# A change to a kernel

A Trainium2 kernel in raw Bass. Each change is traced through the code before it is run; then its result is given, and at the end why.

## The inputs

The reference program's inputs, by name, type and shape:

~~~text
x: float32 [2, 128, 128]
ctx_1024: float32 [2, 2048, 128]
mask_BxSxS2_bk0: bool [2, 128, 2048]
L0_xattn_Wq: float32 [128, 1024]
L0_xattn_Wkv: float32 [128, 2048]
L0_xattn_Wo: float32 [1024, 128]
L0_xattn_bo: float32 [128]
L0_attn_W_DQ: float32 [128, 32]
L0_attn_W_UQ: float32 [32, 128]
L0_attn_W_QR: float32 [32, 64]
L0_attn_W_DKV: float32 [128, 32]
L0_attn_W_UK: float32 [32, 128]
L0_attn_W_UV: float32 [32, 128]
L0_attn_W_KR: float32 [128, 4]
L0_attn_W_O: float32 [128, 128]
L0_ffn_Wr: float32 [128, 8]
L0_ffn_br: float32 [8]
L0_ffn_W1: float32 [8, 128, 512]
L0_ffn_W2: float32 [8, 512, 128]
L1_xattn_Wq: float32 [128, 128]
L1_xattn_Wkv: float32 [256, 128]
L1_xattn_Wo: float32 [128, 128]
L1_xattn_nbias: float32 [1]
L1_attn_W_q: float32 [128, 128]
L1_attn_W_k: float32 [128, 128]
L1_attn_W_v: float32 [128, 128]
L1_attn_b_q: float32 [128]
L1_attn_b_k: float32 [128]
L1_attn_b_v: float32 [128]
L1_ffn_gate_w: float32 [16, 128]
L1_ffn_expert_bias: float32 [16]
L1_ffn_w_gate: float32 [16, 128, 128]
L1_ffn_w_up: float32 [16, 128, 128]
L1_ffn_w_down: float32 [16, 128, 128]
L1_ffn_shared_gate_w: float32 [128, 128]
L1_ffn_shared_up_w: float32 [128, 128]
L1_ffn_shared_down_w: float32 [128, 128]
~~~

## The kernel

This version passes the check below. Parts that the changes do not touch are left out, as marked.

~~~python
from contextlib import ExitStack
import math
import numpy as np
import concourse.bass as bass
from concourse import mybir
F32 = mybir.dt.float32
F32R = mybir.dt.float32r
I32 = mybir.dt.int32
U8 = mybir.dt.uint8
ALU = mybir.AluOpType
ACT = mybir.ActivationFunctionType
AX = mybir.AxisListType
P = 128
B = 2
S = 128
T = B * S
D = 128
CTX = 2048
NBLK = CTX // P
H = 16
DH = 64
QUAD = 4
NQ = B * H // QUAD
CH = CTX // 512
SCALE0 = DH ** -0.5
LAT = 32
DC = D // H
DR = DC // 2
HR = 32
CLIP = 80.0
SCALE_MLA = 1.0 / math.sqrt(DC + DR)
E0 = 8
FF = 512
NF = FF // P
DA = D // H
SCALE1 = 1.0 / math.sqrt(DA)
BIG = 1.0e38
TINY = 1e-32
SCALE_SA = 1.0 / math.sqrt(D)
E1 = 16
TOPK = 8
ROUTE_SCALE = 2.826
EPS = 1e-5
RSQRT_SEED = 0x5F3759DF
FILLS = (3, 5, 4, 4)
WARM = 8
INPUTS = {
# ... lines 48 to 59 left out
    def __init__(self, nc, start, end):
        self.nc, self.at, self.end = nc, start, end
    def take(self, name, shape, dt=F32):
        size = int(np.prod(shape[1:])) * (1 if dt == U8 else 4)
        t = self.nc.alloc_sbuf_tensor_at(name, list(shape), dt, offset=self.at)
        self.at += -(-size // 32) * 32
        assert self.at <= self.end, (name, self.at - self.end)
        return t
def build(nc, ins, out):
    with ExitStack() as ctx:
        def sem(name):
            return ctx.enter_context(nc.semaphore(name))
        def bc(ap, axis, n):
            ap = ap.unsqueeze(axis)
            shape = list(ap.shape)
            shape[axis] = n
            return ap.to_broadcast(shape)
        start = -(-nc.sbuf_base // 32) * 32
        end = nc.sbuf_usable_end
        A = Arena(nc, start, end)
# ... lines 80 to 110 left out
        A = Arena(nc, stage, end)
# ... lines 112 to 119 left out
        ctx_hi = A.take("ctx_hi", (P, B * NBLK, D), F32R)
        ctx_lo = A.take("ctx_lo", (P, B * NBLK, D), F32R)
        pT_at = A.at
        pT_hi = A.take("pT_hi", (P, 3, 512), F32R)
        pT_lo = A.take("pT_lo", (P, 3, 512), F32R)
        u_sb = A.take("u_sb", (P, 512))
        A = Arena(nc, probs_at + QUAD * CTX * 4, qk_at)
        ctx_raw1 = A.take("ctx_raw1", (P, 2, CTX))
        wq0 = A.take("wq0_sb", (P, H * DH))
        wk0_t = A.take("wk0_t_sb", (P, H, D))
        q0T = A.take("q0T", (P, 2, 2, T))
        ctxT_raw0 = Arena(nc, pT_at, end).take("ctxT_raw0", (P, CTX))
        ctx_raw0 = Arena(nc, attn0_at, stage).take("ctx_raw0", (P, CTX))
        A = Arena(nc, stage, probs_at)
        w1 = A.take("w1_sb", (P, E0, FF))
        w2 = A.take("w2_sb", (P, NF, E0, D))
        A = Arena(nc, stage, probs_at)
# ... lines 137 to 141 left out
        A = Arena(nc, probs_at, qk_at)
# ... lines 143 to 158 left out
        A = Arena(nc, qr_at, kr_at)
        oTm = A.take("oTm", (P, B, 4, S))
        A = Arena(nc, ropet_at, qk_at)
        attn_m = A.take("attn_m", (P, B, H, DC))
        attn_mT = A.take("attn_mT", (P, T))
        A = Arena(nc, probs_at, qk_at)
        kstack = A.take("kstack", (P, 4, B * CTX), F32R)
        A = Arena(nc, probs_at, qk_at)
# ... lines 167 to 182 left out
        A = Arena(nc, qk_at, ctx_at)
        ctxT_raw2 = A.take("ctxT_raw2", (P, B * CTX))
        cap = A.take("cap", (P, B * NBLK, S))
        A = Arena(nc, qk_at, ctx_at)
        xm = A.take("xm", (P, B, E0, S))
        g0 = A.take("g0", (P, NF, T))
        yw = A.take("yw", (P, E0, D))
        A = Arena(nc, qk_at, ctx_at)
        qbd = A.take("qbd", (P, B, 4, 4, S), F32R)
        A = Arena(nc, ctx_at, end)
        k1_hi = A.take("k1_hi", (P, B * CTX), F32R)
        k1_lo = A.take("k1_lo", (P, B * CTX), F32R)
        v1_at = A.at
        v1 = A.take("v1", (P, B * NBLK, H, DA + 1))
        k1_raw = Arena(nc, v1_at, end).take("k1_raw", (P, B * CTX))
        A = Arena(nc, ctx_at, end)
# ... lines 199 to 204 left out
        A = Arena(nc, attn0_at, attn0_at + B * H * DH * 4)
# ... lines 206 to 212 left out
        A = Arena(nc, attn0_at + B * H * DH * 4, wo0_at)
# ... lines 214 to 216 left out
        wkvo1 = A.take("wkvo1_sb", (P, 3, D))
        mask_sb = Arena(nc, wo0_at, stage).take("mask_sb", (P, B * NBLK, S), U8)
        ps = ctx.enter_context(nc.psum_tensor("ps", [P, 8, 512], F32))
        load = {n: sem("ld_" + n) for n in (
# ... lines 221 to 223 left out
        chain = sem("dve_chain")
        q0_psum, q0_sb = sem("q0_psum"), sem("q0_sb")
        qk_psum, qk_hi_done, qk_lo_done = sem("qk_psum"), sem("qk_hi_done"), sem("qk_lo_done")
        splitT_hi, splitT_lo = sem("splitT_hi"), sem("splitT_lo")
        split_hi, split_lo = sem("split_hi"), sem("split_lo")
        scored, maxed, exped = sem("scored"), sem("maxed"), sem("exped")
        turned, hi_done, lo_done, pv_done = sem("turned"), sem("hi_done"), sem("lo_done"), sem("pv_done")
        u_copied, o_psum, o_copied = sem("u_copied"), sem("o_psum"), sem("o_copied")
        a0_turned, a0T_act, a0T_dve, proj0 = sem("a0_turned"), sem("a0T_act"), sem("a0T_dve"), sem("proj0")
# ... lines 233 to 242 left out
        rt_psum, rt_z, rt_e, diag_done = sem("rt_psum"), sem("rt_z"), sem("rt_e"), sem("diag_done")
        xm_psum, xm_act, xm_dve = sem("xm_psum"), sem("xm_act"), sem("xm_dve")
        h0_psum, g0_done, y0_psum = sem("h0_psum"), sem("g0_done"), sem("y0_psum")
        kv_psum, kv_act, k1_split = sem("kv_psum"), sem("kv_act"), sem("k1_split")
        q1s_done, qbd_pool = sem("q1s_done"), sem("qbd_pool")
        cap_big, cap_done = sem("cap_big"), sem("cap_done")
        q1_psum, q1_done, qbd_done = sem("q1_psum"), sem("q1_done"), sem("qbd_done")
        s1_psum, w1_done, sq_done, pv1_done = sem("s1_psum"), sem("w1_done"), sem("sq_done"), sem("pv1_done")
        keep_done, relu_done, kept, sq_pool = sem("keep_done"), sem("relu_done"), sem("kept"), sem("sq_pool")
        warm, acc_zero, o1_copied = sem("warm"), sem("acc_zero"), sem("o1_copied")
        o1_turned, o1_norm, o1_turned2, o1_T, o1_proj = (sem("o1_turned"), sem("o1_norm"), sem("o1_turned2"),
                                                         sem("o1_T"), sem("o1_proj"))
        sa_psum, sa_qk, sa_v, sa_score, sa_max, sa_exp, sa_turned, sa_T, sa_out = (
            sem("sa_psum"), sem("sa_qk"), sem("sa_v"), sem("sa_score"), sem("sa_max"), sem("sa_exp"),
            sem("sa_turned"), sem("sa_T"), sem("sa_out"))
        gt_psum, gt_z, gt_e = sem("gt_psum"), sem("gt_z"), sem("gt_e")
        gu_psum, silu_done, h1_done, y1_psum = sem("gu_psum"), sem("silu_done"), sem("h1_done"), sem("y1_psum")
        y1_added, stored = sem("y1_added"), sem("stored")
        def qk_pair(t, n):
            return t[:, 2 * n:2 * n + 2, :, :].rearrange("p h b s -> p (h b s)")
        def ctx_chunk(i):
            part, c = i // 4, i % 4
            b, nat = part // 2, part % 2
            cols = slice(c * 512, (c + 1) * 512)
            raw = (ctxT_raw0, ctx_raw0)[nat][:, cols] if b == 0 else ctx_raw1[:, nat, cols]
            if nat:
                rows = slice(b * NBLK + 4 * c, b * NBLK + 4 * c + 4)
                hi_t, lo_t = (t[:, rows, :].rearrange("p k d -> p (k d)") for t in (ctx_hi, ctx_lo))
            else:
                hi_t, lo_t = (t[:, b * CTX + c * 512:b * CTX + (c + 1) * 512] for t in (ctxT_hi, ctxT_lo))
            return hi_t, lo_t, raw, load[("ctxT0", "ctx0", "ctxT1", "ctx1")[part]]
        def place_q(engine, j):
            rows = slice(HR * j, HR * j + HR)
            view = "p g (b s) -> p b g s"
            return engine.tensor_tensor(qbd_m[rows, :, :, j, :], qr[rows, :, :].rearrange(view, b=B),
                                        ropet[rows, :, :].rearrange(view, b=B), ALU.add)
        def spread_q(engine, c):
            b, g = c // 4, c % 4
            return engine.tensor_tensor(qbd[:, b, g, :, :], bc(q1s[:, g, b * S:(b + 1) * S], 1, 4),
                                        bc(headsel[:], 2, S), ALU.mult)
        NHS = B * H
        NB0 = NQ * NBLK
        UNITS = NBLK // 2
        COMBOS = B * 4
        NU = COMBOS * UNITS
        NKV = B * CTX // 512
        EP = (E1 + 2) // 2
        def c_of(m):
            return m // UNITS
        def is_first(m):
            return m % UNITS == 0
        def nth(m):
            return m - m // UNITS
        block = ctx.enter_context(nc.Block())
        @block.sync
        def _(sp):
            def get(dst, name, s, src=None):
                sp.dma_start(dst, ins[name] if src is None else src).then_inc(load[s], 16)
            get(x[:], "x_tok", "x")
            get(ident[:], "ident", "x")
            get(wq0[:, 0:2 * P], "wq0", "wqk0", ins["wq0"][:, 0:2 * P])
            get(wk0_t[:, 0:QUAD, :], "wk0_t", "wqk0", ins["wk0_t"][:, 0:QUAD, :])
            get(ctxT_raw0[:], "ctx_t", "ctxT0", ins["ctx_t"][:, 0:CTX])
            get(wq0[:, 2 * P:], "wq0", "wqk1", ins["wq0"][:, 2 * P:])
            get(wk0_t[:, QUAD:, :], "wk0_t", "wqk1", ins["wk0_t"][:, QUAD:, :])
            get(ctx_raw0[:], "ctx_nat", "ctx0", ins["ctx_nat"][:, 0:NBLK, :].rearrange("p k d -> p (k d)"))
            get(ctx_raw1[:, 0, :], "ctx_t", "ctxT1", ins["ctx_t"][:, CTX:])
            get(ctx_raw1[:, 1, :], "ctx_nat", "ctx1", ins["ctx_nat"][:, NBLK:, :].rearrange("p k d -> p (k d)"))
            get(wv0[:], "wv0", "vo0")
            get(wo0[:], "wo0", "vo0")
# ... lines 313 to 321 left out
            get(w2[:], "w2", "w2")
            sp.wait_ge(turned, NB0)
            get(wq_mla[:], "wq_mla", "mla")
            sp.wait_ge(o_psum, NQ)
# ... lines 326 to 334 left out
            for t in range(4):
                part = k1_lo if t % 2 else k1_hi
                for g in range(4):
                    sp.dma_start(kstack[32 * t:32 * t + 32, g, :].bitcast(F32),
# ... lines 339 to 348 left out
            get(below[:], "below", "sa")
            sp.wait_ge(y1_added, E1 + 1)
            sp.dma_start(out.rearrange("b s d -> s b d"), x[:]).then_inc(stored, 16)
            sp.wait_ge(stored, 16)
        @block.tensor
        def _(pe):
            mm = nc.tensor.matmul
            def turn_xn(layer):
                pe.wait_ge(xn_ready, layer + 1)
                for b in range(B):
                    last = nc.tensor.transpose(ps[:, 5, b * S:(b + 1) * S], xn[:, b, :], ident[:])
                last.then_inc(xnT_psum, 1)
                pe.wait_ge(xnT_ready, layer + 1)
            pe.wait_ge(warm, 1)
            for _ in range(WARM):
                mm(ps[:, 0, 0:T], zeros[:, 0:P], zeros[:], start=True, stop=True)
            pe.wait_ge(load["x"], 32)
            turn_xn(0)
            def make_qk(i):
                pe.wait_ge(load[f"wqk{min(i, 1)}"], 32)
                for t in range(2):
                    last = mm(ps[:, 4, t * T:(t + 1) * T], wq0[:, (2 * i + t) * P:(2 * i + t + 1) * P], xnT[:],
                              start=True, stop=True)
                last.then_inc(q0_psum, 1)
                pe.wait_ge(q0_sb, i + 1)
                if i:
                    pe.wait_ge(qk_lo_done, 2 * i)
                for j in range(QUAD):
                    last = mm(ps[:, 6 + j // 2, (j % 2) * T:(j % 2 + 1) * T], wk0_t[:, 4 * i + j, :],
                              q0T[:, i % 2, j // 2, :], start=True, stop=True)
                    if j % 2:
                        last.then_inc(qk_psum, 1)
            def scores(hs, c):
                b, h = hs // H, hs % H
                if hs >= 1:
                    pe.wait_ge(exped, 2 * (hs - 1) + c // 2 + 1)
                if hs == 0:
                    pe.wait_ge(splitT_lo, c + 1)
                if hs == H:
                    pe.wait_ge(split_lo, 4 + c + 1)
                cols = slice(b * CTX + c * 512, b * CTX + (c + 1) * 512)
                mm(ps[:, c, :], qk_hi[:, h, b, :], ctxT_hi[:, cols], start=True, stop=False)
                mm(ps[:, c, :], qk_lo[:, h, b, :], ctxT_hi[:, cols], start=False, stop=False)
                last = mm(ps[:, c, :], qk_hi[:, h, b, :], ctxT_lo[:, cols], start=False, stop=True)
                if c % 2:
                    last.then_inc(scored, 1)
            def turn_probs(n):
                q, k = n // NBLK, n % NBLK
                if k == 0:
                    pe.wait_ge(exped, 2 * QUAD * (q + 1))
                if n >= 2:
                    pe.wait_ge(lo_done, n - 1)
                for j in range(QUAD):
                    last = nc.tensor.transpose(ps[:, 4 + n % 2, j * S:(j + 1) * S],
                                               probs[:, q % 2, j, k * P:(k + 1) * P], ident[:])
                last.then_inc(turned, 1)
            def weigh_ctx(n):
                q, k = n // NBLK, n % NBLK
                row = (q // QUAD) * NBLK + k
                if k == 0 and q >= 2:
                    pe.wait_ge(o_copied, q - 1)
                if q % QUAD == 0 and k % 4 == 0:
                    pe.wait_ge(split_lo, (0, 8)[q // QUAD] + k // 4 + 1)
                pe.wait_ge(lo_done, n + 1)
                acc = ps[:, 6 + q % 2, :]
                mm(acc, ctx_hi[:, row, :], pT_hi[:, n % 3, :], start=(k == 0), stop=False)
                mm(acc, ctx_hi[:, row, :], pT_lo[:, n % 3, :], start=False, stop=False)
                mm(acc, ctx_lo[:, row, :], pT_hi[:, n % 3, :], start=False,
                   stop=(k == NBLK - 1)).then_inc(pv_done, 1)
            def project_v(q):
                pe.wait_ge(u_copied, q + 1)
                if q == 0:
                    pe.wait_ge(load["vo0"], 32)
                for j in range(QUAD):
                    h = (q % QUAD) * QUAD + j // 2 * 2
                    last = mm(ps[:, 6 + q % 2, j * P:(j + 1) * P], u_sb[:, j * S:(j + 1) * S],
                              wv0[:, h * DH:(h + 2) * DH], start=True, stop=True)
                last.then_inc(o_psum, 1)
            make_qk(0)
            for step in range(NHS + QUAD):
                n0 = (step - QUAD) * QUAD
                if step < H and step % 2 == 0:
                    pe.wait_ge(qk_lo_done, step // 2 + 1)
                for slot in range(4):
                    if step < NHS and slot < 2:
                        scores(step, 2 * slot)
                        scores(step, 2 * slot + 1)
                    if n0 >= 0:
                        n = n0 + slot
                        if n >= 2:
                            weigh_ctx(n - 2)
                        if n >= 2 + NBLK and (n - 2) % NBLK == 2:
                            project_v((n - 2) // NBLK - 1)
                        turn_probs(n)
                if step < 3:
                    make_qk(step + 1)
            weigh_ctx(NB0 - 2)
            weigh_ctx(NB0 - 1)
            project_v(NQ - 1)
            pe.wait_ge(o_copied, NQ)
            for b in range(B):
                for t in range(H // 2):
                    last = nc.tensor.transpose(ps[:, 2 * b + t // 4, (t % 4) * S:(t % 4 + 1) * S],
                                               attn0[:, b, t * P:(t + 1) * P], ident[:])
            last.then_inc(a0_turned, 1)
            for b in range(B):
                pe.wait_ge((a0T_act, a0T_dve)[b], 1)
                for t in range(H // 2):
                    last = mm(ps[:, 4, b * D:(b + 1) * D], attn0T[:, b, t, :], wo0[:, t, :],
                              start=(t == 0), stop=(t == H // 2 - 1))
            last.then_inc(proj0, 1)
            made = [0]
            def fill(count):
                for n in range(made[0], made[0] + count):
# ... lines 463 to 468 left out
                    if n < NKV:
                        last = mm(ps[:, 6 + n % 2, :], wkvo1[:, 0, :], ctxT_raw2[:, i * 512:(i + 1) * 512],
                                  start=True, stop=True)
                    else:
                        for r in range(4):
                            at = (4 * i + r) * P
                            last = mm(ps[:, 6 + n % 2, r * P:(r + 1) * P], ctxT_raw2[:, at:at + P],
                                      wkvo1[:, 1, :], start=True, stop=True)
                    last.then_inc(kv_psum, 1)
                made[0] += count
            fill(FILLS[0])
            turn_xn(1)
            pe.wait_ge(load["small"], 16 * N_SMALL)
            mm(ps[:, 5, T:2 * T], w_lat[:], xnT[:], start=True, stop=True).then_inc(lat_psum, 1)
            pe.wait_ge(lat_copied, 1)
            pe.wait_ge(load["mla"], 32)
            mm(ps[:, 4, 0:T], wk_mla[:, 4, :], lat_sb[:], start=True, stop=True)
            for g in range(4):
                last = mm(ps[:, g // 2, (g % 2) * T:(g % 2 + 1) * T], wk_mla[:, g, :], lat_sb[:],
                          start=True, stop=True)
            last.then_inc(k_psum, 1)
            for g in range(4):
                last = mm(ps[:, 2 + g // 2, (g % 2) * T:(g % 2 + 1) * T], wq_mla[:, 0, g, :], lat_sb[:],
                          start=True, stop=True)
            last.then_inc(q_psum, 1)
            for b in range(B):
                last = mm(ps[:, 5, b * D:(b + 1) * D], lat_sb[:, b * S:(b + 1) * S], wuv[:],
                          start=True, stop=True)
            last.then_inc(vm_psum, 1)
            pe.wait_ge(kc_read, 1)
            for g in range(4):
                last = mm(ps[:, g // 2, (g % 2) * T:(g % 2 + 1) * T], wq_mla[:, 1, g, :], lat_sb[:],
                          start=True, stop=True)
            last.then_inc(qsw_psum, 1)
            fill(FILLS[1])
# ... lines 504 to 506 left out
            for b in range(B):
                for g in range(4):
                    if b and g % 2 == 0:
                        pe.wait_ge(ms_clip, g // 2 + 1)
                    last = mm(ps[:, g, :], kr[:, g, b * S:(b + 1) * S],
                              qbd_m[:, b, g, :, :].rearrange("p j s -> p (j s)"), start=True, stop=True)
                    if g % 2:
                        last.then_inc(ms_psum, 1)
            pe.wait_ge(vm_done, 1)
            for b in range(B):
                for g in range(4):
                    if g % 2 == 0:
                        pe.wait_ge(ms_masked, 2 * b + g // 2 + 1)
                    for j in range(4):
                        last = mm(ps[HR * j:HR * j + HR, 4 + b, g * S:(g + 1) * S], vx[:, b, 4 * g + j, :],
                                  pm[:, b, g, j, :], start=True, stop=True)
                last.then_inc(mo_psum, 1)
            for b in range(B):
# ... lines 525 to 527 left out
                for g in range(4):
                    last = nc.tensor.transpose(ps[:, b, g * P:(g + 1) * P], oTm[:, b, g, :], ident[:])
                last.then_inc(mo_turned, 1)
            for b in range(B):
                pe.wait_ge(mo_norm, b + 1)
                last = nc.tensor.transpose(ps[:, 2, b * S:(b + 1) * S],
                                           attn_m[:, b, :, :].rearrange("p h d -> p (h d)"), ident[:])
            last.then_inc(mo_turned2, 1)
            pe.wait_ge(mo_T2, 1)
            for b in range(B):
                last = mm(ps[:, 3, b * D:(b + 1) * D], attn_mT[:, b * S:(b + 1) * S], wo_mla[:],
                          start=True, stop=True)
            last.then_inc(mo_proj, 1)
            fill(FILLS[2])
            turn_xn(2)
            for b in range(B):
                last = mm(ps[:, 4, b * E0:(b + 1) * E0], xnT[:, b * S:(b + 1) * S], wr_sb[:],
                          start=True, stop=True)
            last.then_inc(rt_psum, 1)
            fill(FILLS[3])
            assert made[0] == 2 * NKV
            pe.wait_ge(diag_done, 1)
            for b in range(B):
                for eh in range(2):
                    mm(ps[:, 2 * b + eh, :], xn[:, b, :],
                       diag[:, b, 4 * eh:4 * eh + 4, :].rearrange("p e s -> p (e s)"),
                       start=True, stop=True).then_inc(xm_psum, 1)
            pe.wait_ge(load["w1"], 16)
            pe.wait_ge(xm_act, 2)
# ... lines 557 to 573 left out
            for g in range(4):
                last = mm(ps[:, g // 2, (g % 2) * T:(g % 2 + 1) * T], wq1[:, g, :], xnT[:], start=True, stop=True)
            last.then_inc(q1_psum, 1)
            pe.wait_ge(load["kstack"], 16 * 16)
            def scores1(m):
                c, u = m // UNITS, m % UNITS
                b, g = c // 4, c % 4
                if m >= 3:
                    if is_first(m - 3):
                        pe.wait_ge(relu_done, c_of(m - 3) + 1)
                    else:
                        pe.wait_ge(w1_done, nth(m - 3))
                if m == 0:
                    pe.wait_ge(qbd_done, 1)
                elif u == 0:
                    pe.wait_ge(qbd_pool, c)
                for i in range(2):
                    at = b * CTX + (2 * u + i) * P
                    for a in range(2):
                        dst = ps[:, 2 * (m % 3) + a, :].rearrange("p (h i s) -> p h i s", h=2, i=2)[:, :, i, :]
                        last = mm(dst, kstack[:, g, at:at + P], qbd[:, b, g, 2 * a:2 * a + 2, :],
                                  start=True, stop=True)
                last.then_inc(s1_psum, 1)
            def weigh_v(n):
                c, u = n // UNITS, (n + 1) % UNITS
                b, g = c // 4, c % 4
                if u == 1 and c >= 2:
                    pe.wait_ge(o1_copied, c - 1)
                if u == 0:
                    pe.wait_ge(sq_pool, c + 1)
                    p = p_first[:]
                else:
                    at = nth(c * UNITS + u)
                    pe.wait_ge(sq_done, at)
                    p = p_ring[:, (at - 1) % 3, :]
                for i in range(2):
                    k = 2 * u + i
                    for j in range(4):
                        last = mm(ps[HR * j:HR * j + DA + 1, 6 + c % 2, 0:S], v1[:, b * NBLK + k, 4 * g + j, :],
                                  p[:, (2 * j + i) * S:(2 * j + i + 1) * S],
                                  start=(k == 2), stop=(k == 1))
# ... lines 615 to 622 left out
            for c in range(COMBOS):
                if c % 4 == 0:
                    pe.wait_ge(o1_copied, c + 4)
                last = nc.tensor.transpose(ps[:, c // 4, (c % 4) * P:(c % 4 + 1) * P], oT1[:, c, :], ident[:])
            last.then_inc(o1_turned, 1)
            pe.wait_ge(o1_norm, 1)
            for b in range(B):
                last = nc.tensor.transpose(ps[:, 2, b * S:(b + 1) * S],
                                           attn1[:, b, :, :].rearrange("p h d -> p (h d)"), ident[:])
            last.then_inc(o1_turned2, 1)
            pe.wait_ge(o1_T, 1)
            for b in range(B):
                last = mm(ps[:, 3, b * D:(b + 1) * D], attn1T[:, b * S:(b + 1) * S], wkvo1[:, 2, :],
                          start=True, stop=True)
            last.then_inc(o1_proj, 1)
            turn_xn(4)
            pe.wait_ge(load["sa"], 16 * 5)
            for i in range(2):
                mm(ps[:, 0, i * T:(i + 1) * T], wqkv[:, i, :], xnT[:], start=True, stop=True)
            for b in range(B):
                last = mm(ps[:, 1, b * D:(b + 1) * D], xnT[:, b * S:(b + 1) * S], wqkv[:, 2, :],
                          start=True, stop=True)
            last.then_inc(sa_psum, 1)
            pe.wait_ge(sa_qk, 2)
            for b in range(B):
                last = mm(ps[:, 2, b * S:(b + 1) * S], qk_sa[:, 0, b * S:(b + 1) * S],
                          qk_sa[:, 1, b * S:(b + 1) * S], start=True, stop=True)
            last.then_inc(sa_score, 1)
            pe.wait_ge(sa_exp, B)
            for b in range(B):
                last = nc.tensor.transpose(ps[:, 3, b * S:(b + 1) * S], p_sa[:, b, :], ident[:])
            last.then_inc(sa_turned, 1)
            pe.wait_ge(sa_T, 1)
            pe.wait_ge(sa_v, 1)
            for b in range(B):
                last = mm(ps[:, 4, b * D:(b + 1) * D], pT_sa[:, b * S:(b + 1) * S], v_sa[:, b, :],
                          start=True, stop=True)
            last.then_inc(sa_out, 1)
            turn_xn(5)
            for b in range(B):
                last = mm(ps[:, 6, b * E1:(b + 1) * E1], xnT[:, b * S:(b + 1) * S], gate_w[:],
                          start=True, stop=True)
            last.then_inc(gt_psum, 1)
            pe.wait_ge(load["exp1"], 48)
            for i in range(EP):
                if i >= 2:
                    pe.wait_ge(h1_done, i - 1)
                for w, weights in enumerate((wg, wu)):
                    for r in range(2):
                        e = 2 * i + r
                        if e <= E1:
                            last = mm(ps[:, 2 * (i % 2) + w, r * T:(r + 1) * T], weights[:, e, :], xnT[:],
                                      start=True, stop=True)
                last.then_inc(gu_psum, 1)
            for i in range(E1 + 1):
# ... lines 678 to 682 left out
                for b in range(B):
                    last = mm(ps[:, (4, 5, 7)[i % 3], b * D:(b + 1) * D], hT1[:, e, b * S:(b + 1) * S],
                              wd[:, e, :], start=True, stop=True)
                last.then_inc(y1_psum, 1)
        @block.scalar
        def _(act):
            def copy(dst, src):
                return nc.scalar.activation(dst, src, ACT.Copy)
            def copy_xnT(layer):
                act.wait_ge(xnT_psum, layer + 1)
                copy(xnT[:], ps[:, 5, 0:T]).then_inc(xnT_ready, 1)
            def split(i):
                hi_t, _, raw, loaded = ctx_chunk(i)
                act.wait_ge(loaded, 16)
                copy(hi_t, raw).then_inc(splitT_hi, 1)
            def copy_q(i):
                act.wait_ge(q0_psum, i + 1)
                copy(q0T[:, i % 2, :, :].rearrange("p a t -> p (a t)"), ps[:, 4, :]).then_inc(q0_sb, 1)
            def make_qk(i):
                for n in range(2 * i, 2 * i + 2):
                    act.wait_ge(qk_psum, n + 1)
                    copy(qk_pair(qk_hi, n), ps[:, 6 + n % 2, :]).then_inc(qk_hi_done, 1)
            copy_xnT(0)
            split(0)
            copy_q(0)
            split(1)
            make_qk(0)
            split(2)
            split(3)
            def hi(n):
                act.wait_ge(turned, n + 1)
                if n >= 3:
                    act.wait_ge(pv_done, n - 2)
                copy(pT_hi[:, n % 3, :], ps[:, 4 + n % 2, :]).then_inc(hi_done, 1)
            def exp_half(hs, p):
                q, j = hs // QUAD, hs % QUAD
                act.wait_ge(maxed, hs + 1)
                if hs == QUAD and p == 0:
                    act.wait_ge(split_lo, 12)
                if q >= 2 and j == 0 and p == 0:
                    act.wait_ge(turned, NBLK * (q - 1))
                nc.scalar.activation(
                    probs[:, q % 2, j, p * 1024:(p + 1) * 1024].rearrange("p (a n) -> p a n", a=2),
                    ps[:, 2 * p:2 * p + 2, :], ACT.Exp, bias=nmax[:, hs % 2:hs % 2 + 1], scale=SCALE0,
                    accum_out=rowsum[:, hs, p:p + 1]).then_inc(exped, 1)
            def copy_u(q):
                act.wait_ge(pv_done, NBLK * (q + 1))
                if q >= 1:
                    act.wait_ge(o_psum, q)
                copy(u_sb[:], ps[:, 6 + q % 2, :]).then_inc(u_copied, 1)
            for step in range(NHS + QUAD):
                n0 = (step - QUAD) * QUAD
                if n0 >= 1:
                    hi(n0 - 1)
                if n0 >= 0:
                    hi(n0)
                    if n0 >= NBLK and n0 % NBLK == 0:
                        copy_u(n0 // NBLK - 1)
                    hi(n0 + 1)
                if step < 3:
                    copy_q(step + 1)
                if step < NHS:
                    exp_half(step, 0)
                if n0 >= 0:
                    hi(n0 + 2)
                if step < NHS:
                    exp_half(step, 1)
                if step < 3:
                    make_qk(step + 1)
            hi(NB0 - 1)
            copy_u(NQ - 1)
            act.wait_ge(a0_turned, 1)
            copy(attn0T[:, 0, :, :].rearrange("p (a t) s -> p a (t s)", a=2), ps[:, 0:2, :]).then_inc(a0T_act, 1)
            made = [0]
            def fill(count):
                for n in range(made[0], made[0] + count):
                    act.wait_ge(kv_psum, n + 1)
                    bank, i = ps[:, 6 + n % 2, :], n % NKV
                    if n < NKV:
                        cols = slice(i * 512, (i + 1) * 512)
                        copy(k1_raw[:, cols], bank)
                        copy(k1_hi[:, cols], bank).then_inc(kv_act, 1)
                    else:
                        if i == 0:
                            act.wait_ge(zeroed, 4)
                        copy(v1[:, 4 * i:4 * i + 4, :, 0:DA],
                             bank.rearrange("p (k h d) -> p k h d", k=4, h=H)).then_inc(kv_act, 1)
                made[0] += count
            fill(FILLS[0])
            copy_xnT(1)
            act.wait_ge(lat_psum, 1)
            copy(lat_sb[:], ps[:, 5, T:2 * T]).then_inc(lat_copied, 1)
            act.wait_ge(vm_psum, 1)
            act.wait_ge(zeroed, 2)
            copy(vx[:, :, :, 0:DC], ps[:, 5, 0:T].rearrange("p (b h d) -> p b h d", b=B, h=H)).then_inc(vm_done, 1)
            fill(FILLS[1])
            for i in range(2 * B):
# ... lines 780 to 782 left out
            for b in range(B):
                act.wait_ge(mo_psum, b + 1)
                copy(oTm[:, b, :, :].rearrange("p g s -> p (g s)"), ps[:, 4 + b, :]).then_inc(mo_T, 1)
            act.wait_ge(mo_turned2, 1)
            copy(attn_mT[:], ps[:, 2, 0:T]).then_inc(mo_T2, 1)
            fill(FILLS[2])
            copy_xnT(2)
# ... lines 790 to 792 left out
            for i in range(2):
                act.wait_ge(xm_psum, i + 1)
                copy(xm[:, 0, 4 * i:4 * i + 4, :].rearrange("p e s -> p (e s)"), ps[:, i, :]).then_inc(xm_act, 1)
            for f in range(NF):
                act.wait_ge(h0_psum, 2 * (f // 2) + 2)
# ... lines 798 to 803 left out
            def copy_o1(c):
                act.wait_ge(pv1_done, UNITS * (c + 1))
                copy(oT1[:, c, :], ps[:, 6 + c % 2, 0:S]).then_inc(o1_copied, 1)
            def relu_first(c):
                m = c * UNITS
                act.wait_ge(s1_psum, m + 1)
                if c:
                    act.wait_ge(sq_pool, c)
                at = 2 * (m % 3)
                nc.scalar.activation(w_first[:].rearrange("p (a n) -> p a n", a=2), ps[:, at:at + 2, :], ACT.Relu,
                                     bias=nbias[:]).then_inc(relu_done, 1)
            def weighed_at(at):
                return (at - 1) // (UNITS - 1) * UNITS + (at - 1) % (UNITS - 1) + 1
            for m in range(NU):
                if m % UNITS == 3 and m >= UNITS:
                    copy_o1(c_of(m) - 1)
                if m == 0:
                    relu_first(0)
                elif m % UNITS == UNITS - 1 and c_of(m) + 1 < COMBOS:
                    relu_first(c_of(m) + 1)
                if is_first(m):
# ... lines 825 to 832 left out
            act.wait_ge(o1_turned2, 1)
            copy(attn1T[:], ps[:, 2, 0:T]).then_inc(o1_T, 1)
            copy_xnT(4)
            act.wait_ge(sa_psum, 1)
# ... lines 837 to 844 left out
            act.wait_ge(sa_turned, 1)
            copy(pT_sa[:], ps[:, 3, 0:T]).then_inc(sa_T, 1)
            copy_xnT(5)
            act.wait_ge(gt_z, 1)
            nc.scalar.activation(sc1[:, 1, :, :], sc1[:, 0, :, :], ACT.Exp, scale=-1.0).then_inc(gt_e, 1)
            for i in range(EP):
                n = T * (2 if 2 * i + 1 <= E1 else 1)
                act.wait_ge(gu_psum, i + 1)
                if i >= 2:
# ... lines 854 to 871 left out
            def fill(count):
                for i in range(made[0], min(made[0] + count, NKV)):
                    cols = slice(i * 512, (i + 1) * 512)
                    pool.wait_ge(kv_act, i + 1)
                    nc.gpsimd.tensor_tensor(k1_lo[:, cols], k1_raw[:, cols], k1_hi[:, cols],
                                            ALU.subtract).then_inc(k1_split, 1)
                made[0] += count
# ... lines 879 to 906 left out
        def _(dve):
            v = nc.vector
            links = [0]
            def link(ins_):
                links[0] += 1
                ins_.then_inc(chain, 1)
                dve.wait_ge(chain, links[0])
# ... lines 914 to 933 left out
            layer_norm(0)
            def qk_rest(n):
                dve.wait_ge(qk_hi_done, n + 1)
                v.tensor_tensor(qk_pair(qk_lo, n), ps[:, 6 + n % 2, :], qk_pair(qk_hi, n),
                                ALU.subtract).then_inc(qk_lo_done, 1)
            def split_rest(i):
                hi_t, lo_t, raw, _ = ctx_chunk(i)
                dve.wait_ge(splitT_hi, i + 1)
                v.tensor_tensor(lo_t, raw, hi_t, ALU.subtract).then_inc(splitT_lo, 1)
            def split(i):
                hi_t, _, raw, loaded = ctx_chunk(i)
                dve.wait_ge(loaded, 16)
                v.tensor_copy(hi_t, raw).then_inc(split_hi, 1)
            split_rest(0)
            qk_rest(0)
            split_rest(1)
            qk_rest(1)
            split_rest(2)
            split_rest(3)
            def lo(n):
                dve.wait_ge(hi_done, n + 1)
                v.tensor_tensor(pT_lo[:, n % 3, :], ps[:, 4 + n % 2, :], pT_hi[:, n % 3, :],
                                ALU.subtract).then_inc(lo_done, 1)
            def half_max(hs, p):
                dve.wait_ge(scored, 2 * hs + p + 1)
                return v.tensor_reduce(max2[:, p:p + 1], ps[:, 2 * p:2 * p + 2, :], AX.XY, ALU.max)
            def copy_o(q):
                hs = q * QUAD
                b, h = hs // H, hs % H
                r = rden[:, q % 2, :]
                dve.wait_ge(exped, 2 * QUAD * (q + 1))
                link(v.tensor_tensor(r, rowsum[:, hs:hs + QUAD, 0], rowsum[:, hs:hs + QUAD, 1], ALU.add))
                link(v.reciprocal(r, r))
                dve.wait_ge(o_psum, q + 1)
                for e in range(2):
                    s = v.tensor_tensor(
                        attn0[:, b, h * DH:(h + QUAD) * DH].rearrange("p (a f) -> p a f", a=2)[:, :, e * DH:(e + 1) * DH],
                        ps[:, 6 + q % 2, :].rearrange("p (a f) -> p a f", a=2)[:, :, e * (P + DH):e * (P + DH) + DH],
                        bc(r[:, e::2], 2, DH), ALU.mult)
                s.then_inc(o_copied, 1)
            for step in range(NHS + QUAD):
                n0 = (step - QUAD) * QUAD
                if n0 >= 1:
                    lo(n0 - 1)
                if step < NHS:
                    half_max(step, 0)
                if n0 >= 0:
                    lo(n0)
                if step < NHS:
                    link(half_max(step, 1))
                    v.tensor_scalar(nmax[:, step % 2:step % 2 + 1], max2[:, 0:1], max2[:, 1:2], -SCALE0,
                                    ALU.max, ALU.mult).then_inc(maxed, 1)
                if 1 <= step < 4:
                    qk_rest(2 * step)
                    qk_rest(2 * step + 1)
                if step < 3:
                    for i in range(4 * step + 4, 4 * step + 8):
                        split(i)
                if n0 >= 0:
                    lo(n0 + 1)
                    if n0 > NBLK and n0 % NBLK == QUAD:
                        copy_o(n0 // NBLK - 1)
                    lo(n0 + 2)
            lo(NB0 - 1)
            copy_o(NQ - 1)
            dve.wait_ge(a0_turned, 1)
            v.tensor_copy(attn0T[:, 1, :, :].rearrange("p (a t) s -> p a (t s)", a=2), ps[:, 2:4, :])\
                .then_inc(a0T_dve, 1)
            dve.wait_ge(proj0, 1)
            dve.wait_ge(xb_done, 1)
            link(v.tensor_tensor(x[:].rearrange("p b d -> p (b d)"), ps[:, 4, 0:T],
                                 xb[:].rearrange("p b d -> p (b d)"), ALU.add))
            layer_norm(1)
            cos, sin = rope[:, 0, :], rope[:, 1, :]
            rows_gb = "p g (b s) -> p (g b) s"
            def banks(a):
                return ps[:, a:a + 2, :].rearrange("p a (g s) -> p (a g) s", s=S)
            dve.wait_ge(k_psum, 1)
            v.tensor_tensor(ropek[:].rearrange("p (b s) -> p b s", b=B),
# ... lines 1013 to 1085 left out
            for m in range(NU):
# ... lines 1087 to 1090 left out
                if at > 3:
                    dve.wait_ge(sq_done, at - 3)
                k = (c // 4) * NBLK + 2 * u
                bank = 2 * (m % 3)
                v.scalar_tensor_tensor(
# ... lines 1096 to 1162 left out
N_SMALL = 11
def _rope_tables():
    inv = np.float32(10000.0) ** (-np.arange(0, DR, 2, dtype=np.float32) / np.float32(DR))
    ang = np.arange(S, dtype=np.float32)[:, None] * inv
    table = np.zeros((4, HR, 2, S), np.float32)
    table[:, :DC, 0] = 1.0
    for r in range(DR):
        table[:, DC + r, 0] = np.cos(ang[:, r // 2])
        table[:, DC + r, 1] = np.sin(ang[:, r // 2]) * (-1.0 if r % 2 == 0 else 1.0)
    return table.reshape(P, 2, S)
# ... lines 1173 to 1175 left out
    wk0_t = np.zeros((2, DH, H // 2, 2, D), np.float32)
# ... lines 1177 to 1229 left out
def kernel(**inputs):
# ... lines 1231 to 1236 left out
    for name, shape in INPUTS.items():
        a = arrays[name]
        assert a.shape == shape, (name, a.shape, shape)
        ins[name] = nc.dram_tensor(f"in_{name}", shape, mybir.dt.from_np(a.dtype), kind="ExternalInput").ap()
    out = nc.dram_tensor("out_x", (B, S, D), F32, kind="ExternalOutput").ap()
# ... lines 1242 to 1245 left out
~~~

## The check

Each version is built for the chip and then run in the instruction-level simulator with its race detector on. The run must end, and the outputs must be finite and agree with the reference within bounds. A version can fail by a data race, a semaphore race, a deadlock, NaN or inf, wrong values, a read of memory that it has not written, or a refusal by the build. The simulator fills memory that was never written with NaN and refuses most reads of bytes that still belong to an earlier tile. The race detector takes semaphore waits and drains, with what follows from them, as order. Queue order serves between TensorE's matmuls and transposes, except in the row-tile case below; on another engine it does not order a compute instruction's write after an earlier compute instruction's read, whatever the distance. It also counts as data races, when nothing orders them, two engines on one PSUM bank and 32-partition quadrant, reads included; two matmuls from different row tiles of one tiling mode into one bank and quadrant; and two Pool instructions in which different Q7 cores both read or both write the same 16 partitions, the cores being counted from each operand's start partition. A wait on an engine's compute instruction covers its earlier compute instructions. Most reads of SBUF or PSUM bytes last written under another tensor's name are refused, padding included.

## Change 1, to the kernel above

~~~diff
--- before.py
+++ after.py
@@ -258,6 +258,8 @@
         gt_psum, gt_z, gt_e = sem("gt_psum"), sem("gt_z"), sem("gt_e")
         gu_psum, silu_done, h1_done, y1_psum = sem("gu_psum"), sem("silu_done"), sem("h1_done"), sem("y1_psum")
         y1_added, stored = sem("y1_added"), sem("stored")
+        def turn_bank(n):
+            return 4 + n % 2 if n < TAIL else (n - TAIL) % 4
         def qk_pair(t, n):
             return t[:, 2 * n:2 * n + 2, :, :].rearrange("p h b s -> p (h b s)")
         def ctx_chunk(i):
@@ -282,6 +284,7 @@
                                         bc(headsel[:], 2, S), ALU.mult)
         NHS = B * H
         NB0 = NQ * NBLK
+        TAIL = NB0 - NBLK
         UNITS = NBLK // 2
         COMBOS = B * 4
         NU = COMBOS * UNITS
@@ -364,20 +367,20 @@
                 mm(ps[:, 0, 0:T], zeros[:, 0:P], zeros[:], start=True, stop=True)
             pe.wait_ge(load["x"], 32)
             turn_xn(0)
-            def make_qk(i):
+            def make_q(i):
                 pe.wait_ge(load[f"wqk{min(i, 1)}"], 32)
                 for t in range(2):
                     last = mm(ps[:, 4, t * T:(t + 1) * T], wq0[:, (2 * i + t) * P:(2 * i + t + 1) * P], xnT[:],
                               start=True, stop=True)
                 last.then_inc(q0_psum, 1)
-                pe.wait_ge(q0_sb, i + 1)
-                if i:
-                    pe.wait_ge(qk_lo_done, 2 * i)
-                for j in range(QUAD):
-                    last = mm(ps[:, 6 + j // 2, (j % 2) * T:(j % 2 + 1) * T], wk0_t[:, 4 * i + j, :],
-                              q0T[:, i % 2, j // 2, :], start=True, stop=True)
-                    if j % 2:
-                        last.then_inc(qk_psum, 1)
+            def make_qk(n):
+                pe.wait_ge(q0_sb, n // 2 + 1)
+                if n >= 2:
+                    pe.wait_ge(qk_lo_done, n - 1)
+                for j in range(2):
+                    last = mm(ps[:, 6 + n % 2, j * T:(j + 1) * T], wk0_t[:, 2 * n + j, :],
+                              q0T[:, n // 2 % 2, n % 2, :], start=True, stop=True)
+                last.then_inc(qk_psum, 1)
             def scores(hs, c):
                 b, h = hs // H, hs % H
                 if hs >= 1:
@@ -396,10 +399,14 @@
                 q, k = n // NBLK, n % NBLK
                 if k == 0:
                     pe.wait_ge(exped, 2 * QUAD * (q + 1))
-                if n >= 2:
+                if n == 0:
+                    pe.wait_ge(qk_lo_done, H // 2)
+                if n >= TAIL + 4:
+                    pe.wait_ge(lo_done, n - 3)
+                elif 2 <= n < TAIL:
                     pe.wait_ge(lo_done, n - 1)
                 for j in range(QUAD):
-                    last = nc.tensor.transpose(ps[:, 4 + n % 2, j * S:(j + 1) * S],
+                    last = nc.tensor.transpose(ps[:, turn_bank(n), j * S:(j + 1) * S],
                                                probs[:, q % 2, j, k * P:(k + 1) * P], ident[:])
                 last.then_inc(turned, 1)
             def weigh_ctx(n):
@@ -415,6 +422,8 @@
                 mm(acc, ctx_hi[:, row, :], pT_lo[:, n % 3, :], start=False, stop=False)
                 mm(acc, ctx_lo[:, row, :], pT_hi[:, n % 3, :], start=False,
                    stop=(k == NBLK - 1)).then_inc(pv_done, 1)
+                if n >= NBLK and k == 2:
+                    project_v(q - 1)
             def project_v(q):
                 pe.wait_ge(u_copied, q + 1)
                 if q == 0:
@@ -424,7 +433,9 @@
                     last = mm(ps[:, 6 + q % 2, j * P:(j + 1) * P], u_sb[:, j * S:(j + 1) * S],
                               wv0[:, h * DH:(h + 2) * DH], start=True, stop=True)
                 last.then_inc(o_psum, 1)
+            make_q(0)
             make_qk(0)
+            make_qk(1)
             for step in range(NHS + QUAD):
                 n0 = (step - QUAD) * QUAD
                 if step < H and step % 2 == 0:
@@ -433,15 +444,24 @@
                     if step < NHS and slot < 2:
                         scores(step, 2 * slot)
                         scores(step, 2 * slot + 1)
-                    if n0 >= 0:
-                        n = n0 + slot
+                    n = n0 + slot
+                    if 0 <= n < TAIL:
                         if n >= 2:
                             weigh_ctx(n - 2)
-                        if n >= 2 + NBLK and (n - 2) % NBLK == 2:
-                            project_v((n - 2) // NBLK - 1)
                         turn_probs(n)
-                if step < 3:
-                    make_qk(step + 1)
+                    elif n >= TAIL:
+                        if n == TAIL:
+                            turn_probs(n)
+                        weigh_ctx(n - 2)
+                        if n + 1 < NB0:
+                            turn_probs(n + 1)
+                if step < 4:
+                    if step:
+                        make_qk(2 * step)
+                    if step < 3:
+                        make_q(step + 1)
+                    if step:
+                        make_qk(2 * step + 1)
             weigh_ctx(NB0 - 2)
             weigh_ctx(NB0 - 1)
             project_v(NQ - 1)
@@ -713,7 +733,7 @@
                 act.wait_ge(turned, n + 1)
                 if n >= 3:
                     act.wait_ge(pv_done, n - 2)
-                copy(pT_hi[:, n % 3, :], ps[:, 4 + n % 2, :]).then_inc(hi_done, 1)
+                copy(pT_hi[:, n % 3, :], ps[:, turn_bank(n), :]).then_inc(hi_done, 1)
             def exp_half(hs, p):
                 q, j = hs // QUAD, hs % QUAD
                 act.wait_ge(maxed, hs + 1)
@@ -739,8 +759,6 @@
                     if n0 >= NBLK and n0 % NBLK == 0:
                         copy_u(n0 // NBLK - 1)
                     hi(n0 + 1)
-                if step < 3:
-                    copy_q(step + 1)
                 if step < NHS:
                     exp_half(step, 0)
                 if n0 >= 0:
@@ -748,7 +766,9 @@
                 if step < NHS:
                     exp_half(step, 1)
                 if step < 3:
-                    make_qk(step + 1)
+                    copy_q(step + 1)
+                if 1 <= step < 4:
+                    make_qk(step)
             hi(NB0 - 1)
             copy_u(NQ - 1)
             act.wait_ge(a0_turned, 1)
@@ -952,7 +972,7 @@
             split_rest(3)
             def lo(n):
                 dve.wait_ge(hi_done, n + 1)
-                v.tensor_tensor(pT_lo[:, n % 3, :], ps[:, 4 + n % 2, :], pT_hi[:, n % 3, :],
+                v.tensor_tensor(pT_lo[:, n % 3, :], ps[:, turn_bank(n), :], pT_hi[:, n % 3, :],
                                 ALU.subtract).then_inc(lo_done, 1)
             def half_max(hs, p):
                 dve.wait_ge(scored, 2 * hs + p + 1)
@@ -977,15 +997,16 @@
                     lo(n0 - 1)
                 if step < NHS:
                     half_max(step, 0)
+                if 2 <= step <= 4:
+                    qk_rest(2 * step - 2)
                 if n0 >= 0:
                     lo(n0)
                 if step < NHS:
                     link(half_max(step, 1))
                     v.tensor_scalar(nmax[:, step % 2:step % 2 + 1], max2[:, 0:1], max2[:, 1:2], -SCALE0,
                                     ALU.max, ALU.mult).then_inc(maxed, 1)
-                if 1 <= step < 4:
-                    qk_rest(2 * step)
-                    qk_rest(2 * step + 1)
+                if 2 <= step <= 4:
+                    qk_rest(2 * step - 1)
                 if step < 3:
                     for i in range(4 * step + 4, 4 * step + 8):
                         split(i)
~~~

### Trace

1. Diff in order.
 - `turn_bank(n)`: new; banks 4/5 below `TAIL`, banks 0..3 from it on.
 - `TAIL = NB0 - NBLK`: 128 - 16 = 112.
 - PE `make_qk(i)` splits into `make_q(i)` (bank 4, `q0_psum`) and `make_qk(n)` (bank 6 + n % 2, `qk_psum`, with waits on `q0_sb` and `qk_lo_done`).
 - `turn_probs`: new wait at n == 0 on `qk_lo_done`; changed `lo_done` waits; new bank.
 - `weigh_ctx` now calls `project_v(q - 1)` at k == 2.
 - PE main loop: tail turned one block ahead; the q/qk calls at the end of steps 0..3 are reordered.
 - ACT `hi` uses the new bank; `copy_q` moves behind both exps; `make_qk(step)` runs at steps 1..3.
 - DVE `lo` uses the new bank; `qk_rest` moves to steps 2..4, split around `lo(n0)` and the maxima.

2. Indices of the split `make_qk`. The old i, j map to n = 2i + j // 2. `wk0_t[:, 2 * n + j, :]` for n = 3 gives heads 6, 7, as did i = 1, j = 2, 3. `q0T[:, n // 2 % 2, n % 2, :]` for n = 3 gives slot 1, half 1, also as before. Eight pairs, n = 0..7, are made: 0 and 1 before the loop, 2 and 3 in step 1, 4 and 5 in step 2, 6 and 7 in step 3. Nothing is lost.

3. Can bank 4 or `q0T` be overwritten early? `make_q(2)` follows `make_qk(2)`, which waited `q0_sb >= 2`, so `copy_q(1)` has read bank 4. `make_q(3)` follows `make_qk(4)`, which waited `q0_sb >= 3`. `make_q(1)` follows `make_qk(0)`, with `q0_sb >= 1`. For `q0T` slot 0, `copy_q(2)` waits `q0_psum >= 3`, an increment of a matmul issued behind `make_qk(0)` and `make_qk(1)`. The Trainium skill's TensorE page says that matmuls complete in program order, so those reads are over. Slot 1 for `copy_q(3)` is the same with `make_qk(2)` and `make_qk(3)`. Closed.

4. Banks 6/7: `make_qk(n)` waits `qk_lo_done >= n - 1`, that is `qk_rest(n - 2)`, the last reader of the same bank. `qk_rest` itself waited `qk_hi_done`, so ACT's read is covered. Weights: `make_qk(2)` needs the second half of `wk0_t`, and `make_q(1)` has waited `load["wqk1"]` for 32. Closed.

5. Do steps 0..3 progress?
 - Step 0: PE issues scores(0), then `make_q(1)`. ACT runs both exps, then `copy_q(1)`.
 - Step 1: PE runs `make_qk(2)` (`qk_lo_done >= 1`), `make_q(2)`, `make_qk(3)` (`>= 2`); DVE gave both before its loop. ACT runs `copy_q(2)`, then copies pairs 2 and 3: `qk_hi_done` = 4.
 - Step 2: PE's opening wait is `qk_lo_done >= 2`, met. DVE runs half_max(2,0), `qk_rest(2)`, the second max, `qk_rest(3)`: count 4. PE's `make_qk(4)` needs 3 and `make_qk(5)` needs 4. ACT copies pairs 4 and 5.
 - Step 3: DVE runs `qk_rest(4)` and `qk_rest(5)`: count 6. PE's `make_qk(6)` needs 5 and `make_qk(7)` needs 6. ACT copies pairs 6 and 7: `qk_hi_done` = 8.
 All move. The count of `qk_lo_done` entering step 4 is 6.

6. Step 4, n0 = 0, on each engine.
 PE: step // 2 + 1 = 3 is met. Slot 0 issues scores(4,0) and scores(4,1), so `scored` reaches 9. Then n = 0 < `TAIL`: `turn_probs(0)` waits `exped >= 8` (steps 0..3 done, met) and then
 `if n == 0: pe.wait_ge(qk_lo_done, H // 2)`, which is 8.
 DVE: `half_max(4, 0)` waits `scored >= 9`, met. `if 2 <= step <= 4: qk_rest(2 * step - 2)` is `qk_rest(6)`: count 7. Next comes `if n0 >= 0: lo(n0)`, that is `lo(0)`, with `dve.wait_ge(hi_done, 1)`. Only after it come `half_max(4, 1)` and `qk_rest(2 * step - 1)` = `qk_rest(7)`, the eighth increment.
 ACT: n0 = 0 runs `hi(0)`, which waits `turned >= 1`, incremented only by the last transpose of `turn_probs(0)`.

7. Question: can any other increment lift `qk_lo_done` to 8? The only `.then_inc(qk_lo_done, 1)` printed is in `qk_rest`, and `qk_rest(7)` sits behind `lo(0)` in DVE's in-order stream. So PE needs `qk_rest(7)`; `qk_rest(7)` needs `lo(0)` passed; `lo(0)` needs `hi(0)`; `hi(0)` needs `turn_probs(0)`, which PE is holding. The cycle is closed. There is a second tie: `half_max(4, 1)` also precedes `qk_rest(7)` and waits `scored >= 10`, from scores(4,3) in slot 1, behind the same PE wait. Before the change both `qk_rest` calls of step 3 were finished ahead of `lo(0)`, so no such loop existed.

8. Remaining places: the tail. `turn_probs(112)` waits `exped >= 64`, so exps and maxima have left banks 0..3. `turn_probs(116)` returns to bank 0 with `lo_done >= 113`, that is `lo(112)`. The last, n = 127, uses bank 3; `weigh_ctx(127)` waits `lo_done >= 128` before the later attn0 transposes reuse it. `project_v(6)` runs after `weigh_ctx(114)`; `copy_u(6)` waits `pv_done >= 112`, already passed by then. `pT_hi` slots stay guarded by `pv_done >= n - 2`. These would hold if reached.

9. The omitted lines (`_layout`, `fill`, `layer_norm` and others) are not guessed at; none is needed for the cycle, which lies in printed code. No race was found in steps 0..3. The stall at step 4 is certain on every schedule, since each wait is on an in-order stream: PE, ACT and DVE should stop there for ever, and Sync's store should never be reached. The forecast is a hang.

Verdict before the run: it deadlocks (chance of passing: 2 in 100).

### Result

The version deadlocked.

~~~text
DeadlockException: Deadlock detected!
simulate(): machine quiescent with 53 timeline(s) still parked — deadlock:
  core 0 I-185: parked on SemWait { wait: SyncWait { sync_type: semaphore, id: 131, ant_name: Some("scored"), wait_mode: sem_ge_imm, wait_value: Some(64), wait_reg: None }, receive_overhead_ns: 0 }
  core 0 I-3372: parked on SemWait { wait: SyncWait { sync_type: semaphore, id: 134, ant_name: Some("turned"), wait_mode: sem_ge_imm, wait_value: Some(1), wait_reg: None }, receive_overhead_ns: 8 }
  core 0 I-364: parked on SemWait { wait: SyncWait { sync_type: semaphore, id: 126, ant_name: Some("qk_lo_done"), wait_mode: sem_ge_imm, wait_value: Some(8), wait_reg: None }, receive_overhead_ns: 29 }
[cut]
~~~

## Trying a fix

Steps 6 and 7 found this: I-364 is PE waiting `qk_lo_done` at 8, I-3372 ACT waiting `turned` at 1. The transposes need only count 7, which frees bank 6; `lo_done` at 17 already covers `qk_rest(7)` before bank 7 is reused. The message is cut.

~~~diff
--- before.py
+++ after.py
@@ -401,5 +401,5 @@
                     pe.wait_ge(exped, 2 * QUAD * (q + 1))
                 if n == 0:
-                    pe.wait_ge(qk_lo_done, H // 2)
+                    pe.wait_ge(qk_lo_done, H // 2 - 1)
                 if n >= TAIL + 4:
                     pe.wait_ge(lo_done, n - 3)
~~~

`qk_rest(6)` gives count 7 ahead of `lo(0)` and needs only scores already issued, so `turn_probs(0)` proceeds. `weigh_ctx(0)` writes bank 6 after that read. `weigh_ctx(16)` first writes bank 7 and waits for `lo(16)`, behind `qk_rest(7)` on DVE. The risk is a fault in the tail or in left-out lines that the deadlock hid; the printed tail waits recount correctly, so a pass is likely. Chance of passing: 90 in 100.

The patched version passed the check.

The run confirms that the deadlock is gone and hid no second fault that the check sees; the patched version was not run on a chip. The patch cures it and gives up nothing of the change. "The transposes need only count 7" is false: they write bank 4, and `weigh_ctx(0)` waits `lo_done >= 1`, which covers `qk_rest(6)`. "Needs only scores already issued" omits `qk_hi_done >= 7`, met in step 3.

## Why change 1 failed

The rule comes from the code: each engine's stream meets its waits in order, so no wait may ask for an increment that itself waits, or stands behind work that waits, directly or through other engines, for an instruction queued after that wait. Before the change both last `qk_rest` calls ran in step 3, ahead of the first `lo`. The hang guide of the Trainium skill lists unsatisfiable semaphore waits as a cause of hangs, so a chip would hang too (not run).

The trace in hindsight. The forecast was right, by the real cause. Step 7 decided it, with the counts of steps 5 and 6.

Step 4 is false in one phrase, "the second half of `wk0_t`": the load `wk0_t[:, QUAD:, :]` brings heads 4 to 15, 12 of 16. The wait it names does cover them, so its conclusion stands.

The result settles the stall at loop step 4. That loop steps 0 to 3 and the tail, which the trace's step 8 follows, are sound is borne out by the patched version, which has the same lines there and passed. The cycle rested on no left-out line, and the trace named no second fault.

To carry over. When the producers of a semaphore are moved in an engine's stream, or a wait on it is added, moved or raised, find the increment that reaches the count. List what stands ahead of it in its stream, and check that neither it nor any of that work depends, directly or through other engines, on an instruction queued after the wait.
